# A change to a kernel

A Trainium2 kernel in raw Bass. Each change is traced through the code before it is run; then its result is given, and at the end why.

## The inputs

From the reference program:

~~~python
kernel_name = 'mk_lm_tower_d2_tok_ids768_r4_3ac4ac'
~~~

The reference program's inputs, by name, type and shape:

~~~text
x: int32 [128, 128]
L0_tok_emb: float32 [8000, 192]
L0_tok_norm_w: float32 [2, 192]
L0_tok_in_proj_w: float32 [2, 192, 768]
L0_tok_conv_w: float32 [2, 384, 1, 4]
L0_tok_conv_b: float32 [2, 384]
L0_tok_x_proj_w: float32 [2, 384, 44]
L0_tok_dt_proj_w: float32 [2, 12, 384]
L0_tok_dt_proj_b: float32 [2, 384]
L0_tok_A_log: float32 [2, 384, 16]
L0_tok_D: float32 [2, 384]
L0_tok_out_proj_w: float32 [2, 384, 192]
L0_attn_W_in: float32 [192, 768]
L0_attn_conv_w: float32 [384, 1, 4]
L0_attn_conv_b: float32 [384]
L0_attn_W_x: float32 [384, 44]
L0_attn_W_dt: float32 [12, 384]
L0_attn_b_dt: float32 [384]
L0_attn_A_log: float32 [384, 16]
L0_attn_D: float32 [384]
L0_attn_W_out: float32 [384, 192]
L0_ffn_Wqk: float32 [192, 384]
L0_ffn_bqk: float32 [384]
L0_ffn_Wv: float32 [3, 192, 64]
L0_ffn_bv: float32 [3, 64]
L0_ffn_conv_w: float32 [64, 1, 3]
L0_ffn_conv_b: float32 [64]
L0_ffn_glob: float32 [4, 64]
L0_ffn_pos_bias: float32 [64, 64]
L0_ffn_Wg1: float32 [192, 32]
L0_ffn_bg1: float32 [32]
L0_ffn_Wg2: float32 [32, 3]
L0_ffn_bg2: float32 [3]
L0_ffn_Wp: float32 [192, 192]
L0_ffn_bp: float32 [192]
L1_attn_Wq: float32 [192, 192]
L1_attn_bq: float32 [192]
L1_attn_Wk: float32 [192, 192]
L1_attn_bk: float32 [192]
L1_attn_Wv: float32 [192, 192]
L1_attn_bv: float32 [192]
L1_attn_Wo: float32 [192, 192]
L1_attn_bo: float32 [192]
L1_ffn_in_weight: float32 [768, 192]
L1_ffn_in_bias: float32 [768]
L1_ffn_out_weight: float32 [768, 192]
~~~

## The kernel

This version passes the check below. Parts that the changes do not touch are left out, as marked.

~~~python
from contextlib import ExitStack
import concourse.bass as bass
from concourse import mybir
F32, BF16 = mybir.dt.float32, mybir.dt.bfloat16
U32 = mybir.dt.uint32
ALU, ACT, AX = mybir.AluOpType, mybir.ActivationFunctionType, mybir.AxisListType
P = 128
EPS = 1e-5
MASKED = 3.0e38
LARGEST_LOG = 80.0
LEAST_RATE, ENDLESS = 1.0e-30, 200.0
EXP_SET = "natural_log_exp_and_others"
DVE_LINKS = (140, 156)
# ... lines 14 to 33 stand in the diff
GATE, GATE_COPY, GATE2, TOP, TOP_EXP = 8, 9, 10, (12, 15, 19), (14, 18)
QK, QK_COPY = (13, 14, 15, 16), (14, 15, 16, 17)
EV, EV_COPY, QC = (12, 14), (13, 15), 17
UNIT, H_UNIT = 3, 3
SCORE, LEAST, EXPS, PT, PT_COPY, AV, AV_OVER = 18, 19, 20, 24, 25, 26, 28
# ... lines 39 to 45 left out
def upto(i, per, k):
    value = i * per + k
    return max(value, 0) if isinstance(value, int) else value
class Silent:
    def wait_ge(self, *_):
        return self
    def matmul(self, *_, **__):
        return self
    def transpose(self, *_, **__):
        return self
    def then_inc(self, *_):
        return self
def tower(nc, A, out, scratch):
    B, T = 128, 128
    V_, C = A["emb"].shape
    SEQS = 4
    S = 2
    ROUNDS = B // (SEQS * S)
    N = SEQS * T
    KC, CH = 96, C // 96
    DI = A["out_w"].shape[1]
    MB = DI // P
    L = 3
    NS = A["A_log"].shape[2]
    R = A["dt_w"].shape[1]
    XD = R + 2 * NS
    SLOTS = S * L
    assert NS * MB == BEATS
    E, HD = 3, 64
    H, DH, HG = 12, 16, 4
    HGS = H // HG
    HID_ = A["ffn_wi"].shape[1]
    FB = HID_ // P
    UNITS = 4
    GATHER = 16 * SEQS
# ... lines 81 to 90 stand in the diff
        def sb(name, shape, dt=F32):
            return ctx.enter_context(nc.sbuf_tensor(name, shape, dt))
        def sem(name):
            return ctx.enter_context(nc.semaphore(name))
        in_w = sb("in_w", [KC, L, CH, 2 * DI])
        norm_w = sb("norm_w", [KC, 2, CH])
        conv_w = sb("conv_w", [P, L, MB, 4])
        conv_b = sb("conv_b", [P, L, MB])
# ... lines 99 to 101 left out
        decay = sb("decay", [P, L, MB, NS])
# ... lines 103 to 106 left out
        gate1_w = sb("gate1_w", [KC, CH, 32])
        gate1_b = sb("gate1_b", [32, 1])
# ... lines 109 to 117 left out
        k_w = sb("k_w", [KC, CH, H, 32])
        q_b = sb("q_b", [P, HGS])
        k_b = sb("k_b", [P, HGS])
        v_w = sb("v_w", [KC + 1, CH, H, DH + 1])
        o_w = sb("o_w", [KC + 1, CH, C])
        ffn_wi = sb("ffn_wi_sb", [KC, CH, HID_])
        ffn_bi = sb("ffn_bi_sb", [P, FB])
        ffn_wo = sb("ffn_wo_sb", [P, FB, C])
        ident = sb("ident", [P, P])
        identb = sb("identb", [P, P], BF16)
        causal = sb("causal", [P, SEQS, P], BF16)
        ones = sb("ones", [1, P])
# ... lines 130 to 135 stand in the diff
        gate = [sb(f"gate{s}", [P, MB, N]) for s in range(S)]
        w = [sb(f"w{s}", [P, MB, N]) for s in range(S)]
# ... lines 138 to 144 stand in the diff
        ht = [sb(f"ht{s}", [P, SEQS, C]) for s in range(S)]
        fetched = sb("fetched", [P, SEQS, C])
        stats = sb("stats", [P, 2, SEQS, 6])
        mean_var = sb("mean_var", [P, 2, SEQS, 2])
        var = sb("var", [P, 2, SEQS])
# ... lines 150 to 154 left out
        qk = sb("qk", [P, 2 * HGS, N])
        vv = sb("vv", [P, SEQS, H * (DH + 1)])
        mixed = sb("mixed", [P, SEQS, C])
        t_xT = sb("t_xT", [KC + 1, CH, N])
# ... lines 159 to 165 left out
        g1 = qk[0:32, 5, :]
# ... lines 167 to 169 left out
        dA = [ctx.enter_context(nc.psum_tensor(f"dA{x}", [P, 512], F32)) for x in range(DECAYS)]
        y_sum = [ctx.enter_context(nc.psum_tensor(f"y_sum{d}", [P, 512], F32)) for d in range(MB)]
        outputs = ctx.enter_context(nc.psum_tensor("outputs", [P, 512], F32))
        small = outputs[:, 264:324].rearrange("p (x b e) -> p x b e", b=SEQS, e=E)
        bank = [ctx.enter_context(nc.psum_tensor(f"side{x}", [P, 512], F32)) for x in range(SIDE)]
        loaded, ids_loaded, gathered, stored, bc_stored = map(sem, ("loaded", "ids_loaded", "gathered", "stored", "bc_stored"))
        bw_loaded = [sem(f"bw_loaded{x}") for x in range(ROWS)]
        cw_loaded = [sem(f"cw_loaded{x}") for x in range(ROWS)]
        consts, consts_dve, log_a_capped, log_a, set_up, diag_set, rows_ready, rows_picked = map(
            sem, ("consts", "consts_dve", "log_a_capped", "log_a", "set_up", "diag_set", "rows_ready", "rows_picked"))
        gate_pool, gate_dve, gate_sp = map(sem, ("gate_pool", "gate_dve", "gate_sp"))
        full = [sem(f"full{x}") for x in range(SIDE)]
        free = [sem(f"free{x}") for x in range(SIDE)]
        exp_ready, in_ready, scanned, first_weighed, weighed, summed = map(
            sem, ("exp_ready", "in_ready", "scanned", "first_weighed", "weighed", "summed"))
        y_free, h_moved, h_copied = map(sem, ("y_free", "h_moved", "h_copied"))
        stat_ready, var_ready, root_ready, rstd_ready, xn_ready = map(
            sem, ("stat_ready", "var_ready", "root_ready", "rstd_ready", "xn_ready"))
        tap_ready, u_ready, gate_ready, soft_ready, w_ready, delta_set = map(
            sem, ("tap_ready", "u_ready", "gate_ready", "soft_ready", "w_ready", "delta_set"))
        t_stat, t_var, t_root, t_rstd, t_xn = map(sem, ("t_stat", "t_var", "t_root", "t_rstd", "t_xn"))
        top_in, top_out, top_done, qc_ready, least_ready, hid_ready, out_full, out_free = map(
            sem, ("top_in", "top_out", "top_done", "qc_ready", "least_ready", "hid_ready", "out_full", "out_free"))
        dve_link, act_link, pool_link = map(sem, ("dve_link", "act_link", "pool_link"))
        weights = [
            (in_w[:, 0:2], A["in_w"].rearrange("l (k p) n -> p l k n", p=KC)),
            (in_w[:, 2], A["in_w2"].rearrange("(k p) n -> p k n", p=KC)),
            (norm_w[:], A["norm_w"].rearrange("l (k p) -> p l k", p=KC)),
            (conv_w[:, 0:2], A["conv_w"].rearrange("l (m p) o k -> p l m (o k)", p=P)),
            (conv_w[:, 2], A["conv_w2"].rearrange("(m p) o k -> p m (o k)", p=P)),
# ... lines 200 to 233 left out
        for to, name in ((q_w, "Wq"), (k_w, "Wk")):
# ... lines 235 to 237 left out
        for to, name in ((q_b, "bq"), (k_b, "bk")):
# ... lines 239 to 254 left out
        def group_of(k):
            return k // SLOTS, k % SLOTS % S, k % SLOTS // S
        def tail_at(part, k, beat):
            if k == 5:
                return (0, 0, beat - TAIL0) if part != "last" and beat >= TAIL0 else None
            if part == "first" or k < 0:
                return None
            return (-1, 0, k * BEATS + BEATS - TAIL0 + beat) if k < 2 else (-1, 1, (k - 2) * BEATS + beat)
        def units(beat, at, count):
            x, off = divmod(beat - at, UNIT if count == E else H_UNIT)
            return x if off == 0 and 0 <= x < count else None
        def ahead(k, beat, lead):
            return (k, beat + lead) if beat + lead < BEATS else (k + 1, beat + lead - BEATS)
        def behind(k, beat, lag):
# ... lines 269 to 281 stand in the diff
            if key in places[part]:
                k = places[part][key]
            else:
                before_ = "first" if part == "first" else "loop"
                k = places[before_][(key[0] + 1,) + key[1:]] - per
            return start + k
        def bank_of(part, i, key):
            n = fill_no(part, i, key)
            return n % SIDE, upto(0 if part == "first" else i, fills["loop"] // SIDE, n // SIDE + 1)
        def last_in_banks(part, i, keys, own=None):
            latest = {}
            for n in [fill_no(part, i, key) for key in keys] + ([] if own is None else [fill_no(part, i, own) - SIDE]):
                if part != "first" or n >= 0:
                    latest[n % SIDE] = max(latest.get(n % SIDE, n), n)
            return [(x, upto(0 if part == "first" else i, fills["loop"] // SIDE, n // SIDE + 1)) for x, n in sorted(latest.items())]
        parts = (("first", -1, SLOTS), ("loop", 0, SLOTS), ("last", 0, 5))
        def tensor_program(pe, part, i, numbering=False):
            place = places[part]
            count = [0]
            def fill(name, after=()):
                if numbering:
                    place[name] = fills[part]
                    fills[part] += 1
                    return bank[0], full[0]
                for x, value in last_in_banks(part, i, after, name):
                    pe.wait_ge(free[x], value)
                x, _ = bank_of(part, i, name)
                return bank[x], full[x]
            def turn(name, src, after=()):
                tile, filled = fill(name, after)
# ... lines 312 to 314 left out
                ins.then_inc(filled, 1)
            def from_xT(name, src, weight, m, after=()):
                tile, filled = fill(name, after)
                for k in range(CH):
                    ins = pe.matmul(tile[0:m, :], weight(k), src[0:KC, k, :], start=k == 0, stop=k == CH - 1)
                ins.then_inc(filled, 1)
            def to_tokens(name, src, weight, p, cols=C, after=()):
                tile, filled = fill(name, after)
                for b in range(2 * p, 2 * p + 2):
                    to = tile[:, (b % 2) * cols:(b % 2 + 1) * cols]
# ... lines 325 to 327 left out
                ins.then_inc(filled, 1)
            def scan_sums(k, beat):
# ... lines 330 to 332 left out
                _, s, l = group_of(k)
# ... lines 334 to 337 left out
                if m < DW:
                    pe.wait_ge(first_weighed, upto(i, SLOTS * NS * DW, (k * NS + n) * DW + m + 1))
                else:
                    pe.wait_ge(weighed, upto(i, SLOTS * NS * PW, (k * NS + n) * PW + m - DW + 1))
                pe.matmul(y_sum[m][:, :], ident[:, :], state[n % HRS][:, m, :], start=False, stop=n == NS - 1
                          ).then_inc(summed, 1)
            def post(k, beat):
                _, s, l = group_of(k - 1)
                if beat in OUT:
                    p = OUT.index(beat)
                    pe.wait_ge(y_free, upto(i, SLOTS * MB, k * MB))
                    tile, filled = fill((0, k, "out", p))
                    for b in range(2 * p, 2 * p + 2):
                        for m in range(MB):
                            ins = pe.matmul(tile[:, (b % 2) * C:(b % 2 + 1) * C], gate[s][:, m, b * T:(b + 1) * T],
                                            out_w[:, l, m, :], start=m == 0, stop=m == MB - 1)
                    ins.then_inc(filled, 1)
            def before(k, beat):
                k += 1
                r, s, l = group_of(k)
                name = (r, k % SLOTS)
# ... lines 359 to 366 stand in the diff
                    pe.wait_ge(u_ready, upto(i, SLOTS, k + 1))
                    tile, filled = fill(name + ("x",))
                    for m in range(MB):
                        ins = pe.matmul(tile[0:XD, :], x_w[:, l, m, :], u[:, m, :], start=m == 0, stop=m == MB - 1)
                    ins.then_inc(filled, 1)
                if beat in DT:
                    m = DT.index(beat)
                    tile, filled = fill(name + ("dt", m), [name + ("x",)])
                    pe.matmul(tile[:, :], dt_w[:, l, m * P:(m + 1) * P], x_dbl[0:R, :], start=True, stop=True
                              ).then_inc(filled, 1)
# ... lines 377 to 381 left out
            def turned(name, x):
                return [name + ("xT", x, k) for k in range(CH)]
            def attend(name, beat, t, count, at_score, at_pt, at_av, scores, width, t0):
                a = units(beat, at_score, count)
                if a is not None:
                    scores(a)
                a = units(beat, at_pt, count)
                if a is not None:
                    tile, filled = fill(name + ("pT", t0 + a), [name + ("score", t0 + a)])
                    for b in range(SEQS):
                        ins = pe.transpose(tile[:, b * P:(b + 1) * P], probs[(t0 + a) % 2][:, b, :], ident[:, :])
# ... lines 393 to 399 stand in the diff
                            pe.wait_ge(free[x_], value)
                    if a == 0 and count == E:
                        pe.wait_ge(top_done, upto(i, 2, t + 1))
                    if a % at_once == 0:
                        pe.wait_ge(out_free, upto(i, 2 * OUTPUTS, t * OUTPUTS + x + 1))
                    for b in range(SEQS):
                        at = a % at_once * SEQS + b
                        ins = pe.matmul(outputs[:, at * width:(at + 1) * width], probsT[(t0 + a) % 2][:, b, :],
                                        vv[:, b, a * width:(a + 1) * width], start=True, stop=True)
                    if a % at_once == at_once - 1:
                        ins.then_inc(out_full, 1)
# ... lines 411 to 424 stand in the diff
                    from_xT(name + ("qk", m), t_xT, lambda k: qk_w[:, k, first:first + parts_], parts_)
                if beat in EV:
                    to_tokens(name + ("v", EV.index(beat)), t_xT, lambda p, k: ev_w[0:p, k, :, :].rearrange("p e d -> p (e d)"), EV.index(beat), E * (HD + 1))
                def scores(e):
                    if e == 0:
                        pe.wait_ge(qc_ready, upto(i, 2, t + 1))
                    tile, filled = fill(name + ("score", e), [name + ("v", p) for p in range(2)] + [name + ("qk", m) for m in range(4)])
                    pe.matmul(tile[:, :], identb[:, :], causal[:, :, :].rearrange("p b k -> p (b k)"),
                              start=True, stop=False, skip_group_check=True)
                    q_, k_ = ((qc[0:HD], k01[0:HD]), (q01[HD:P], k01[HD:P]), (q2[0:HD], k2[0:HD]))[e]
                    for b in range(SEQS):
                        at = slice(b * T, (b + 1) * T)
                        ins = pe.matmul(tile[:, at], q_[:, at], k_[:, at], start=False, stop=True, skip_group_check=True)
# ... lines 438 to 444 stand in the diff
                    to_tokens(name + ("proj", p), t_xT, lambda p_, k: ep_w[0:p_, k, :], p, after=[name + ("yT", k) for k in range(CH)])
            def heads(name, beat, t):
                norm_turned(name, 1, beat, t)
                if beat in Q:
                    x = Q.index(beat)
                    g, weight = x % HGS, (q_w, k_w)[x // HGS]
                    from_xT(name + ("q", x), t_xT, lambda k: weight[:, k, g * HG:(g + 1) * HG, :].rearrange("p h c -> p (h c)"), P,
                            turned(name, 1))
                if beat in V:
                    to_tokens(name + ("v1", V.index(beat)), t_xT, lambda p, k: v_w[0:p, k, :, :].rearrange("p h c -> p (h c)"), V.index(beat), H * (DH + 1))
                def scores(a):
                    rows_, g = slice(32 * (a % HG), 32 * (a % HG) + 32), a // HG
                    tile, filled = fill(name + ("score", E + a), [name + ("v1", p) for p in range(2)] + [name + ("q", x) for x in range(2 * HGS)])
# ... lines 458 to 460 left out
                    ins.then_inc(filled, 1)
                attend(name, beat, t, H, H_SCORE, H_PT, H_AV, scores, DH + 1, E)
                if beat in HYT:
                    pe.wait_ge(out_free, upto(i, 2 * OUTPUTS, (t + 1) * OUTPUTS + 1))
# ... lines 465 to 468 left out
            def mlp(name, beat, t):
# ... lines 470 to 473 left out
                if beat in FFN:
                    p = FFN.index(beat)
                    pe.wait_ge(hid_ready, upto(i, 2, t + 1))
                    tile, filled = fill(name + ("ffn", p))
# ... lines 478 to 481 left out
                    ins.then_inc(filled, 1)
# ... lines 483 to 500 left out
        for part in places:
# ... lines 502 to 508 left out
        def _(pe):
# ... lines 510 to 515 left out
            tensor_program(pe, "last", ROUNDS)
        def sync_program(sp, part, i):
            def wait_free(*keys):
                for x, value in last_in_banks(part, i, keys):
                    sp.wait_ge(free[x], value)
                    sp.sem_inc(gate_sp, 1)
            def load_inputs(k, n):
                _, s, _ = group_of(k)
# ... lines 524 to 527 left out
                sp.wait_ge(in_ready, upto(i, SLOTS * BEATS, (row + 1 - ROWS) * MB))
                sp.sem_inc(gate_sp, 1)
                sp.dma_start(bw[row % ROWS][:, :], scratch[s:s + 1, 0, n, :].broadcast_to([P, N])).then_inc(bw_loaded[row % ROWS], 16)
            def load_outputs(k, n):
                _, s, _ = group_of(k)
                row = k * NS + n
                sp.wait_ge(first_weighed, upto(i, SLOTS * NS * DW, (row + 1 - ROWS) * DW))
                sp.sem_inc(gate_sp, 1)
                sp.wait_ge(weighed, upto(i, SLOTS * NS * PW, (row + 1 - ROWS) * PW))
                sp.sem_inc(gate_sp, 1)
                sp.dma_start(cw[row % ROWS][:, :], scratch[s:s + 1, 1, n, :].broadcast_to([P, N])).then_inc(cw_loaded[row % ROWS], 16)
            for name_, first, last in parts:
                if name_ != part:
                    continue
                for k in range(first, last):
                    for beat in range(BEATS):
                        for load, early in ((load_inputs, LEAD + 5), (load_outputs, 3)):
                            k_, x = ahead(k, beat, early)
                            if part != "last" and k_ >= 0 and x % MB == 0:
                                load(k_, x // MB)
                        if part != "last" and beat == STORE:
                            r, s, _ = group_of(k + 1)
# ... lines 550 to 552 left out
                        if at is not None and at[2] - ML == OUTPUT:
                            r, s, _ = at
# ... lines 555 to 557 left out
        def _(sp):
            sp.sem_inc(stored, 16)
            sp.dma_start(ids, A["ids"]).then_inc(ids_loaded, 16)
            for to, src in weights:
                sp.dma_start(to, src).then_inc(loaded, 16)
            sp.wait_ge(consts_dve, 1)
            for to, src in padded:
                sp.dma_start(to, src).then_inc(loaded, 16)
# ... lines 566 to 571 left out
            for x in range(ROWS):
                sp.wait_ge(bw_loaded[x], 16 * len(range(x, SLOTS * ROUNDS * NS + 3, ROWS)))
                sp.wait_ge(cw_loaded[x], 16 * len(range(x, SLOTS * ROUNDS * NS + 1, ROWS)))
        def pool_program(pool, part, i):
# ... lines 576 to 591 left out
            def make_input(k, x):
                _, s, _ = group_of(k)
# ... lines 594 to 597 left out
                if m == 0:
                    pool.wait_ge(bw_loaded[row % ROWS], upto(i, 16 * SLOTS * NS // ROWS, 16 * (row // ROWS + 1)))
                pool.wait_ge(summed, upto(i, SLOTS * BEATS, k * BEATS + x + 1 - HRS * MB))
                pool.tensor_tensor(state[n % HRS][:, m, :], w[s][:, m, :], bw[row % ROWS][:, :], ALU.mult).then_inc(in_ready, 1)
            def weigh(k, x):
                n, m = divmod(x, MB)
                row = k * NS + n
                if m == DW:
                    pool.wait_ge(cw_loaded[row % ROWS], upto(i, 16 * SLOTS * NS // ROWS, 16 * (row // ROWS + 1)))
                pool.wait_ge(scanned, upto(i, SLOTS * BEATS, k * BEATS + x + 1))
                pool.tensor_tensor(state[n % HRS][:, m, :], state[n % HRS][:, m, :], cw[row % ROWS][:, :], ALU.mult
                                   ).then_inc(weighed, 1)
# ... lines 610 to 648 left out
            for name_, first, last in parts:
                if name_ != part:
                    continue
                for k in range(first, last):
                    for beat in range(BEATS):
                        k_, x = ahead(k, beat, LEAD)
                        if part != "last" and k_ >= 0:
                            make_input(k_, x)
                        k_, x = behind(k, beat, 2)
# ... lines 658 to 668 left out
        def _(pool):
# ... lines 670 to 698 left out
        def scalar_program(act, part, i):
# ... lines 700 to 705 left out
            def take(name):
                x, value = bank_of(part, i, name)
                act.wait_ge(full[x], value)
                return bank[x], free[x]
            def emptied(*names):
                for x, value in last_in_banks(part, i, names):
                    act.wait_ge(free[x], value)
            def copy(name, to, parts_=P, func=ACT.Copy, cols=N, **how):
                tile, freed = take(name)
                act.activation(to, tile[0:parts_, 0:cols], func, **how).then_inc(freed, 1)
            def wait_decays_bank(k, what):
                k, kind, x = bank_before(k, what)
                n, m = divmod(x, MB)
                if kind == "soft":
                    act.wait_ge(delta_set, upto(i, SLOTS * MB, (k + 1) * MB + x + 1))
                elif m < DW:
                    act.wait_ge(first_weighed, upto(i, SLOTS * NS * DW, (k * NS + n) * DW + m + 1))
                else:
                    act.wait_ge(scanned, upto(i, SLOTS * BEATS, k * BEATS + x + 1))
            def decays(k, x):
                _, s, l = group_of(k)
                n, m = divmod(x, MB)
                if n == 0:
                    act.wait_ge(delta_set, upto(i, SLOTS * MB, (k + 1) * MB))
                wait_decays_bank(k, ("scan", x))
                act.activation(decays_bank(k, ("scan", x))[:, :], delta[s][:, m, :], ACT.Exp, scale=decay[:, l, m, n:n + 1]).then_inc(exp_ready, 1)
            def soften(k, m):
                _, s, _ = group_of(k + 1)
                wait_decays_bank(k, ("soft", m))
                if m:
                    act.wait_ge(delta_set, upto(i, SLOTS * MB, (k + 1) * MB + m))
                e = decays_bank(k, ("soft", m))
                link(act.activation(e[:, :], spare[:, m, :], ACT.Exp, scale=-1.0))
                act.activation(w[s][:, m, :], e[:, :], ACT.Ln, bias=1.0)
                act.activation(spare[:, m, :], e[:, :], ACT.Copy, bias=1.0, scale=-0.5).then_inc(soft_ready, 1)
            def set_delta(k, m):
                _, s, l = group_of(k + 1)
                act.wait_ge(w_ready, upto(i, SLOTS * MB, (k + 1) * MB + m + 1))
                to = delta[s][:, m, :].rearrange("p (b t) -> p b t", t=T)
                act.activation(to[:, :, 0], endless[:, l * MB + m:l * MB + m + 1].broadcast_to([P, SEQS]), ACT.Copy)
# ... lines 746 to 750 left out
            def normalise(x, rms, to, src):
                for b in range(SEQS):
                    if rms:
                        ins = act.activation(to[:, b, :], src[:, b, :], ACT.Copy, scale=rstd[:, x, b:b + 1])
                    else:
                        ins = act.activation(to[:, b, :], src[:, b, :], ACT.Identity, scale=rstd[:, x, b:b + 1],
                                             bias=shift[:, x, b:b + 1])
                return ins
            def before(k, beat):
# ... lines 760 to 765 left out
                if beat == NORM_X:
                    act.wait_ge(rstd_ready, upto(i, SLOTS, k + 1))
                    act.wait_ge(in_ready, upto(i, SLOTS * BEATS, (k - 1) * BEATS))
                    normalise(0, l < 2, xn[s], h[s] if l else fetched).then_inc(xn_ready, 1)
                    if l == 0:
                        act.wait_ge(h_moved, upto(i, SLOTS, k - 1))
                        act.activation(h[s][:, :, :], fetched[:, :, :], ACT.Copy).then_inc(h_copied, 1)
                if beat in TURNED:
                    kk = TURNED.index(beat)
# ... lines 775 to 792 stand in the diff
                    copy(name + ("x",), x_dbl[:, :], XD)
                if beat in DT_COPY:
                    m = DT_COPY.index(beat)
                    tile, freed = take(name + ("dt", m))
                    act.activation(delta[s][:, m, :], tile[:, :], ACT.Relu, bias=dt_b[:, l, m:m + 1])
                    act.activation(spare[:, m, :], tile[:, :], ACT.Abs, bias=dt_b[:, l, m:m + 1]).then_inc(freed, 1)
                if beat + 2 in SOFT:
                    m = SOFT.index(beat + 2)
                    emptied(name + ("dt", m))
# ... lines 802 to 812 left out
            def values(name, p, cols):
                tile, freed = take(name + (p,))
                act.activation(vv[:, 2 * p:2 * p + 2, 0:cols], tile[:, 0:2 * cols].rearrange("p (b c) -> p b c", b=2),
                               ACT.Copy).then_inc(freed, 1)
            def attend(name, beat, count, at_exps, at_copy, t, t0):
                a = units(beat, at_exps, count)
                if a is not None:
                    tile, freed = take(name + ("score", t0 + a))
                    act.wait_ge(least_ready, upto(i, 2 * TAIL_UNITS, t * TAIL_UNITS + t0 + a + 1))
                    for b in range(SEQS):
                        ins = act.activation(probs[(t0 + a) % 2][:, b, :], tile[:, b * P:(b + 1) * P], ACT.Exp,
                                             bias=least[:, (t0 + a) % UNITS, b:b + 1], scale=-1.0)
                    ins.then_inc(freed, 1)
                a = units(beat, at_copy, count)
                if a is not None:
                    copy(name + ("pT", t0 + a), probsT[(t0 + a) % 2][:, :, :].rearrange("p b k -> p (b k)"))
# ... lines 829 to 835 stand in the diff
                    act.activation(small[:, 2 * x], small[:, 2 * x], ACT.Exp).then_inc(top_out, 1)
                if beat in QK_COPY:
                    m = QK_COPY.index(beat)
                    to, parts_ = ((q01, P), (k01, P), (q2, HD), (k2, HD))[m]
                    copy(name + ("qk", m), to[0:parts_, :], parts_, ACT.Identity, bias=qk_b[0:parts_, m:m + 1],
                         scale=1.0 if m % 2 else -(HD ** -0.5))
                if beat in EV_COPY:
                    values(name + ("v",), EV_COPY.index(beat), E * (HD + 1))
                attend(name, beat, E, EXPS, PT_COPY, t, 0)
                if beat in YT_COPY:
                    kk = YT_COPY.index(beat)
                    copy(name + ("yT", kk), t_xT[0:KC, kk, :], KC)
            def heads(name, beat, t):
                norm_turned(name, 1, beat, t)
                if beat in Q_COPY:
                    x = Q_COPY.index(beat)
                    g = x % HGS
                    copy(name + ("q", x), qk[:, x, :], P, ACT.Identity, bias=(q_b, k_b)[x // HGS][:, g:g + 1],
                         scale=1.0 if x // HGS else -(DH ** -0.5))
# ... lines 855 to 860 left out
            def mlp(name, beat, t):
                norm_turned(name, 2, beat, t)
                if beat in HID_COPY:
                    m = HID_COPY.index(beat)
                    copy(name + ("hid", m), hid[:, m, :], P, ACT.Identity, bias=ffn_bi[:, m:m + 1])
                if beat == GELU:
                    emptied(*[name + ("hid", m) for m in range(FB)])
                    act.activation(hid[:, :, :], hid[:, :, :], ACT.Gelu).then_inc(hid_ready, 1)
                    act.preload_act_table_set(EXP_SET)
            for name_, first, last in parts:
                if name_ != part:
                    continue
                for k in range(first, last):
# ... lines 874 to 882 stand in the diff
                        if at is not None:
                            r, s, beat_ = at
                            t = 2 * r + s
                            experts((r, s), beat_ - EX, t)
# ... lines 887 to 890 left out
        def _(act):
            act.wait_ge(loaded, LOADED)
            act.wait_ge(log_a_capped, 1)
            act.activation(decay[:, :, :, :], decay[:, :, :, :], ACT.Exp).then_inc(log_a, 1)
# ... lines 895 to 901 left out
        def vector_program(dve, part, i):
# ... lines 903 to 908 left out
            def take(name):
                x, value = bank_of(part, i, name)
                dve.wait_ge(full[x], value)
                return bank[x], free[x]
            def emptied(*names):
                for x, value in last_in_banks(part, i, names):
                    dve.wait_ge(free[x], value)
            def scan(k, beat):
                n, m = divmod(beat, MB)
                to = state[n % HRS][:, m, :]
                dve.wait_ge(in_ready, upto(i, SLOTS * BEATS, k * BEATS + beat + 1))
                dve.wait_ge(exp_ready, upto(i, SLOTS * BEATS, k * BEATS + beat + 1))
                tile = decays_bank(k, ("scan", beat))
                dve.tensor_tensor_scan(out=tile[:, :] if m < DW else to, data0=tile[:, :], data1=to, initial=0.0,
                                       op0=ALU.mult, op1=ALU.add).then_inc(scanned, 1)
            def weigh(k, n, m):
                row = k * NS + n
                tile = decays_bank(k, ("scan", n * MB + m))
                if m == 0:
                    dve.wait_ge(cw_loaded[row % ROWS], upto(i, 16 * SLOTS * NS // ROWS, 16 * (row // ROWS + 1)))
                dve.wait_ge(scanned, upto(i, SLOTS * BEATS, k * BEATS + n * MB + m + 1))
                dve.tensor_tensor(state[n % HRS][:, m, :], tile[:, :], cw[row % ROWS][:, :], ALU.mult
                                  ).then_inc(first_weighed, 1)
            def add_to(to, before_, tile, p):
                return dve.tensor_tensor(to[:, 2 * p:2 * p + 2, :], before_[:, 2 * p:2 * p + 2, :],
                                         tile[:, 0:2 * C].rearrange("p (b c) -> p b c", b=2), ALU.add)
            def post(k, beat):
                r, s, l = group_of(k - 1)
                if beat in Y:
                    d = Y.index(beat)
                    if d == 0:
                        dve.wait_ge(gate_ready, upto(i, SLOTS, k))
                    dve.wait_ge(summed, upto(i, SLOTS * BEATS, k * BEATS - MB + d + 1))
                    dve.tensor_tensor(gate[s][:, d, :], y_sum[d][:, :], gate[s][:, d, :], ALU.mult).then_inc(y_free, 1)
                if beat in RES:
# ... lines 944 to 948 left out
                    tile, freed = take((0, k, "out", p))
                    add_to(ht[s] if l == 2 else h[s], h[s], tile, p).then_inc(freed, 1)
# ... lines 951 to 961 left out
            def before(k, beat):
# ... lines 963 to 965 left out
                if beat in STAT:
                    half = STAT.index(beat)
# ... lines 968 to 972 left out
                if beat in CONV:
                    m = CONV.index(beat)
                    tile, freed = take(name + ("in", m))
                    x = tile[:, :].rearrange("p (b t) -> p b t", t=T)
                    acc = u[:, m, :].rearrange("p (b t) -> p b t", t=T)
                    dve.wait_ge(tap_ready, upto(i, SLOTS * MB, k * MB + m + 1))
# ... lines 979 to 984 left out
                    ins.then_inc(freed, 1)
# ... lines 986 to 993 left out
            def norm(x, beat, s):
                if beat in T_STAT:
                    half = T_STAT.index(beat)
                    ins = statistics(1, ht[s], half)
                    if half:
                        ins.then_inc(t_stat, 1)
            def attend(name, beat, t, count, at_least, at_over, t0, width, weights_=None):
                a = units(beat, at_least, count)
                if a is not None:
                    tile, _ = take(name + ("score", t0 + a))
                    dve.tensor_reduce(least[:, (t0 + a) % UNITS, :], tile[:, :].rearrange("p (b k) -> p b k", k=P), AX.X, ALU.min
                                      ).then_inc(least_ready, 1)
                a = units(beat, at_over, count)
                if a is not None:
# ... lines 1008 to 1014 stand in the diff
                            dve.wait_ge(top_done, upto(i, 2, t + 1))
                        link(dve.tensor_tensor(over, rden[:, a, :], weights_[:, :, a], ALU.mult))
                        dve.tensor_tensor(mixed[:, :, a * width:(a + 1) * width], sums[:, :, 0:width],
                                          over.unsqueeze(2).broadcast_to([P, SEQS, width]), ALU.mult).then_inc(out_free, 1)
                    elif a % TOGETHER == TOGETHER - 1:
# ... lines 1020 to 1026 stand in the diff
            def residual(name, p, s, last):
                tile, freed = take(name + (p,))
                add_to(ht[s], ht[s], tile, p).then_inc(freed, 1)
                if p == 1 and not last:
                    emptied(name + (0,), name + (1,))
            def top_two(name, beat, t):
                shifted, gates, tops, weights_ = (small[:, x] for x in range(4))
                gates_sb, left = small_sb[:, 0], small_sb[:, 1]
                most, total = small1[:, 0], small1[:, 1]
# ... lines 1036 to 1046 stand in the diff
                    link(dve.tensor_reduce(total, shifted, AX.X, ALU.add))
                    link(dve.reciprocal(total, total))
                    link(dve.tensor_tensor(gates, shifted, spread(total), ALU.mult))
                    dve.tensor_copy(gates_sb, gates)
                    link(dve.tensor_reduce(most, gates, AX.X, ALU.max))
                    dve.tensor_tensor(tops, gates, spread(most), ALU.subtract).then_inc(top_in, 1)
                if beat == TOP[2]:
# ... lines 1054 to 1064 left out
                    dve.tensor_tensor(weights_, tops, spread(total), ALU.mult).then_inc(top_done, 1)
# ... lines 1066 to 1115 left out
        def _(dve):
# ... lines 1117 to 1123 left out
            dve.sem_inc(out_free, 1)
            dve.memset(t_xT[KC:KC + 1, 0, :], 1.0).then_inc(consts_dve, 1)
# ... lines 1126 to 1134 left out
            dve.tensor_scalar(decay[:, :, :, :], decay[:, :, :, :], LARGEST_LOG, None, ALU.min).then_inc(log_a_capped, 1)
# ... lines 1136 to 1143 left out
            dve.tensor_reduce(endless[:, :], decay[:, :, :, :].rearrange("p l m n -> p (l m) n"), AX.X, ALU.min).then_inc(consts_dve, 1)
# ... lines 1145 to 1149 left out
            dve.tensor_scalar(decay[:, :, :, :], decay[:, :, :, :], LEAST_RATE, -1.0, ALU.max, ALU.mult).then_inc(set_up, 1)
# ... lines 1151 to 1170 left out
def kernel(**inputs):
# ... lines 1172 to 1177 left out
    for name, given in _INS.items():
# ... lines 1179 to 1181 left out
        A[name] = nc.dram_tensor(f"in_{name}_dram", a.shape, _mybir.dt.from_np(a.dtype), kind="ExternalInput").ap()
# ... lines 1183 to 1187 left out
~~~

## The check

Each version is built for the chip and then run in the instruction-level simulator with its race detector on. The run must end, and the outputs must be finite and agree with the reference within bounds. A version can fail by a data race, a semaphore race, a deadlock, NaN or inf, wrong values, a read of memory that it has not written, or a refusal by the build. The simulator fills memory that was never written with NaN and refuses most reads of bytes that still belong to an earlier tile.

## Change 1, to the kernel above

~~~diff
--- before.py
+++ after.py
@@ -14,20 +14,22 @@
 ACT_LINKS = (29, 30)
 POOL_LINKS = (40, 60)
 BEATS = 48
-LEAD, LAG = 2, 3
+LEAD, LAG = 3, 3
+EARLY = (2, 4, 4)
 Y = (2, 3, 4)
 OUT = (5, 6)
 RES = (6, 8)
 STAT = (8, 9)
 NORM_VAR, NORM_ROOT, NORM_STEP, NORM_X = 10, 11, 12, 13
 TURN, TURNED = (13, 14), (14, 15)
-IN, IN_COPY, CONV = (15, 17, 19, 16, 18, 20), (16, 18, 20, 17, 19, 21), (17, 19, 21)
+IN, IN_COPY, CONV = (15, 17, 19), (16, 18, 20), (17, 19, 21)
+GATES, GATES_COPY = (24, 28, 32), (25, 29, 33)
 SILU = 22
 NEXT_ROWS = 20
 XPROJ, XCOPY = 23, 24
 STORE = 27
 DT, DT_COPY = (26, 27, 29), (27, 28, 30)
-SOFT = (29, 33, 39)
+SOFT = (31, 34, 40)
 TAIL0 = 11
 T_STAT, T_VAR, T_ROOT, T_STEP, T_X, T_TURN, T_TURNED = (0, 1), 2, 3, 4, 5, (5, 6), (6, 7)
 EX, HE, ML = 0, 41, 108
@@ -81,10 +83,10 @@
     HRS, ROWS = 4, 3
     DW = 1
     PW = MB - DW
-    SIDE, DECAYS = 2, 2
+    SIDE, DECAYS, DRY = 3, 1, 3
     TAIL_UNITS = E + H
     TOGETHER = H // 2
-    OUTPUTS = E + H // TOGETHER
+    OUTPUTS = 2 + E + H // TOGETHER
     places = {"first": {}, "loop": {}, "last": {}}
     fills = {"first": 0, "loop": 0, "last": 0}
     with ExitStack() as ctx:
@@ -130,6 +132,7 @@
         rows = sb("rows", [P, B + 2 * SEQS], U32)
         rows_now = sb("rows_now", [P, SEQS], U32)
         state = [sb(f"state{x}", [P, MB, N]) for x in range(HRS)]
+        dry = [sb(f"dry{x}", [P, N]) for x in range(DRY)]
         bw = [sb(f"bw{x}", [P, N]) for x in range(ROWS)]
         cw = [sb(f"cw{x}", [P, N]) for x in range(ROWS)]
         delta = [sb(f"delta{s}", [P, MB, N]) for s in range(S)]
@@ -138,7 +141,7 @@
         u = sb("u", [P, MB, N])
         spare = sb("spare", [P, MB, N])
         x_dbl = sb("x_dbl", [XD, N])
-        xT = spare[:, :, :].rearrange("p m n -> p (m n)")[0:KC, 0:CH * N].rearrange("p (k n) -> p k n", n=N)
+        xT = sb("xT", [KC, CH, N])
         xn = [w[s][:, :, :].rearrange("p m n -> p (m n)")[:, 0:SEQS * C].rearrange("p (b c) -> p b c", c=C)
               for s in range(S)]
         h = [sb(f"h{s}", [P, SEQS, C]) for s in range(S)]
@@ -269,13 +272,20 @@
             return (k, beat - lag) if beat >= lag else (k - 1, beat - lag + BEATS)
         turns = []
         for x in range(BEATS):
-            turns += [("scan", x)] + [("soft", m) for m in range(MB) if SOFT[m] == x]
-        assert len(turns) == BEATS + MB and SLOTS * len(turns) % DECAYS == 0
+            turns += [("scan", x)] * (x % MB < DW) + [("soft", m) for m in range(MB) if SOFT[m] == x]
+        assert len(turns) == NS * DW + MB and SLOTS * len(turns) % DECAYS == 0
         def decays_bank(k, what):
+            if what not in turns:
+                n, m = divmod(what[1], MB)
+                return dry[((k * NS + n) * PW + m - DW) % DRY]
             return dA[(k * len(turns) + turns.index(what)) % DECAYS]
         def bank_before(k, what):
-            x = turns.index(what) - DECAYS
-            return (k if x >= 0 else k - 1,) + turns[x]
+            if what not in turns:
+                n, m = divmod(what[1], MB)
+                n, m = divmod((k * NS + n) * PW + m - DW - DRY, PW)
+                return n // NS, "scan", n % NS * MB + m + DW
+            k_, x = divmod(turns.index(what) - DECAYS, len(turns))
+            return (k + k_,) + turns[x]
         def fill_no(part, i, key):
             per = fills["loop"]
             start = {"first": 0, "loop": fills["first"] - per, "last": fills["first"] - per}[part]
@@ -359,8 +369,8 @@
                 if beat in TURN:
                     pe.wait_ge(xn_ready, upto(i, SLOTS, k + 1))
                     turn(name + ("xT", TURN.index(beat)), xn[s])
-                if beat in IN:
-                    m = IN.index(beat)
+                if beat in IN + GATES:
+                    m = (IN + GATES).index(beat)
                     from_xT(name + ("in", m), xT, lambda kk: in_w[:, l, kk, m * P:(m + 1) * P], P,
                             [name + ("xT", kk) for kk in range(CH)])
                 if beat == XPROJ:
@@ -393,7 +403,7 @@
                     ins.then_inc(filled, 1)
                 a = units(beat, at_av, count)
                 if a is not None:
-                    x, at_once = (a, 1) if count == E else (E + a // TOGETHER, TOGETHER)
+                    x, at_once = (2 + a, 1) if count == E else (2 + E + a // TOGETHER, TOGETHER)
                     if not numbering:
                         values = [name + ("v" if count == E else "v1", p) for p in range(2)] if a == 0 else []
                         for x_, value in last_in_banks(part, i, [name + ("pT", t0 + a)] + values):
@@ -411,14 +421,20 @@
             def experts(name, beat, t):
                 norm_turned(name, 0, beat, t)
                 if beat == GATE:
-                    from_xT(name + ("gate", 0), t_xT, lambda k: gate1_w[:, k, :], 32, turned(name, 0))
+                    if not numbering:
+                        for x, value in last_in_banks(part, i, turned(name, 0)):
+                            pe.wait_ge(free[x], value)
+                    pe.wait_ge(out_free, upto(i, 2 * OUTPUTS, t * OUTPUTS + 1))
+                    for k in range(CH):
+                        ins = pe.matmul(outputs[0:32, :], gate1_w[:, k, :], t_xT[0:KC, k, :], start=k == 0, stop=k == CH - 1)
+                    ins.then_inc(out_full, 1)
                 if beat == GATE2:
-                    tile, filled = fill(name + ("gate", 1), [name + ("gate", 0)])
+                    pe.wait_ge(out_free, upto(i, 2 * OUTPUTS, t * OUTPUTS + 2))
                     for b in range(SEQS):
-                        to = tile[:, b * E:(b + 1) * E]
+                        to = outputs[:, b * E:(b + 1) * E]
                         pe.matmul(to, g1[:, b * T:(b + 1) * T], gate2_w[:, :], start=True, stop=False)
                         ins = pe.matmul(to, ones[:, :], gate2_b[:, :], start=False, stop=True)
-                    ins.then_inc(filled, 1)
+                    ins.then_inc(out_full, 1)
                 if beat in QK:
                     m = QK.index(beat)
                     first, parts_ = ((0, P), (C, P), (P, HD), (C + P, HD))[m]
@@ -438,7 +454,7 @@
                     ins.then_inc(filled, 1)
                 attend(name, beat, t, E, SCORE, PT, AV, scores, HD + 1, 0)
                 if beat in YT:
-                    pe.wait_ge(out_free, upto(i, 2 * OUTPUTS, t * OUTPUTS + E + 1))
+                    pe.wait_ge(out_free, upto(i, 2 * OUTPUTS, t * OUTPUTS + 2 + E + 1))
                     turn(name + ("yT", YT.index(beat)), mixed)
                 if beat in PROJ:
                     p = PROJ.index(beat)
@@ -775,18 +791,23 @@
                     copy(name + ("xT", kk), xT[:, kk, :], KC)
                 if beat in IN_COPY:
                     m = IN_COPY.index(beat)
-                    if m < MB:
-                        if m == 0:
-                            act.wait_ge(summed, upto(i, SLOTS * BEATS, (k - 1) * BEATS + MB))
-                        tile, _ = take(name + ("in", m))
-                        act.activation(u[:, m, :], tile[:, :], ACT.Identity, bias=conv_b[:, l, m:m + 1],
-                                       scale=conv_w[:, l, m, 3:4]).then_inc(tap_ready, 1)
-                    else:
-                        copy(name + ("in", m), gate[s][:, m - MB, :])
+                    if m == 0:
+                        act.wait_ge(summed, upto(i, SLOTS * BEATS, (k - 1) * BEATS + MB))
+                    tile, _ = take(name + ("in", m))
+                    act.activation(u[:, m, :], tile[:, :], ACT.Identity, bias=conv_b[:, l, m:m + 1],
+                                   scale=conv_w[:, l, m, 3:4]).then_inc(tap_ready, 1)
+                if beat in GATES_COPY:
+                    m = GATES_COPY.index(beat)
+                    copy(name + ("in", MB + m), gate[s][:, m, :])
                 if beat == SILU:
-                    emptied(*[name + ("in", m) for m in range(2 * MB)])
+                    ready = [name + ("in", m) for m in range(MB)]
+                    if k:
+                        r_, s_, _ = group_of(k - 1)
+                        ready += [(r_, (k - 1) % SLOTS, "in", MB + m) for m in range(MB)]
+                    emptied(*ready)
                     act.activation(u[:, :, :], u[:, :, :], ACT.Silu).then_inc(u_ready, 1)
-                    act.activation(gate[s][:, :, :], gate[s][:, :, :], ACT.Silu).then_inc(gate_ready, 1)
+                    if k:
+                        act.activation(gate[s_][:, :, :], gate[s_][:, :, :], ACT.Silu).then_inc(gate_ready, 1)
                     act.preload_act_table_set(EXP_SET)
                 if beat == XCOPY:
                     act.wait_ge(bc_stored, upto(i, 16 * SLOTS, 16 * k))
@@ -829,7 +850,8 @@
             def experts(name, beat, t):
                 norm_turned(name, 0, beat, t)
                 if beat == GATE_COPY:
-                    copy(name + ("gate", 0), g1, 32, ACT.Relu, bias=gate1_b[:, 0:1])
+                    act.wait_ge(out_full, upto(i, 2 * OUTPUTS, t * OUTPUTS + 1))
+                    act.activation(g1, outputs[0:32, :], ACT.Relu, bias=gate1_b[:, 0:1]).then_inc(out_free, 1)
                 if beat in TOP_EXP:
                     x = TOP_EXP.index(beat)
                     act.wait_ge(top_in, upto(i, 2 * 2, t * 2 + x + 1))
@@ -874,9 +896,10 @@
                     for beat in range(BEATS):
                         if part != "last" and beat in SOFT:
                             set_delta(k, SOFT.index(beat))
-                        k_, x = ahead(k, beat, 2)
-                        if part != "last" and k_ >= 0:
-                            decays(k_, x)
+                        for m in range(MB):
+                            k_, x = ahead(k, beat, EARLY[m])
+                            if part != "last" and k_ >= 0 and x % MB == m:
+                                decays(k_, x)
                         if part != "last":
                             before(k, beat)
                         at = tail_at(part, k, beat)
@@ -1008,7 +1031,7 @@
                     if weights_ is not None:
                         sums = outputs[:, 0:SEQS * (width + 1)].rearrange("p (b c) -> p b c", b=SEQS)
                         over = rden[:, a, :]
-                        dve.wait_ge(out_full, upto(i, 2 * OUTPUTS, t * OUTPUTS + a + 1))
+                        dve.wait_ge(out_full, upto(i, 2 * OUTPUTS, t * OUTPUTS + 2 + a + 1))
                         link(dve.reciprocal(over, sums[:, :, width]))
                         over = coef[:, a, :]
                         if a == 0:
@@ -1020,7 +1043,7 @@
                         half = a // TOGETHER
                         sums = outputs[:, 0:TOGETHER * SEQS * (width + 1)].rearrange("p (a b c) -> p a b c", a=TOGETHER, b=SEQS)
                         to = mixed[:, :, half * TOGETHER * width:(half + 1) * TOGETHER * width].rearrange("p b (a c) -> p a b c", c=width)
-                        dve.wait_ge(out_full, upto(i, 2 * OUTPUTS, t * OUTPUTS + E + half + 1))
+                        dve.wait_ge(out_full, upto(i, 2 * OUTPUTS, t * OUTPUTS + 2 + E + half + 1))
                         link(dve.reciprocal(rdens[:, :, :], sums[:, :, :, width]))
                         dve.tensor_tensor(to, sums[:, :, :, 0:width], rdens[:, :, :].unsqueeze(3).broadcast_to([P, TOGETHER, SEQS, width]),
                                           ALU.mult).then_inc(out_free, 1)
@@ -1036,11 +1059,11 @@
                 def spread(x):
                     return x.unsqueeze(2).broadcast_to([P, SEQS, E])
                 if beat == TOP[0]:
-                    tile, freed = take(name + ("gate", 1))
-                    logits = tile[:, 0:SEQS * E].rearrange("p (b e) -> p b e", e=E)
+                    dve.wait_ge(out_full, upto(i, 2 * OUTPUTS, t * OUTPUTS + 2))
+                    logits = outputs[:, 0:SEQS * E].rearrange("p (b e) -> p b e", e=E)
                     link(dve.tensor_reduce(most, logits, AX.X, ALU.max))
-                    dve.tensor_tensor(shifted, logits, spread(most), ALU.subtract).then_inc(freed, 1)
-                    emptied(name + ("gate", 1))
+                    dve.tensor_tensor(shifted, logits, spread(most), ALU.subtract).then_inc(out_free, 1)
+                    dve.wait_ge(out_free, upto(i, 2 * OUTPUTS, t * OUTPUTS + 3))
                     dve.sem_inc(top_in, 1)
                 if beat == TOP[1]:
                     dve.wait_ge(top_out, upto(i, 2 * 2, t * 2 + 1))
~~~

### Trace

1. Hunks in order.
 - Constants: `LEAD` 2→3, new `EARLY = (2, 4, 4)`, `IN` cut to three beats, `GATES`/`GATES_COPY` added, `SOFT` (31, 34, 40).
 - Banks: `SIDE, DECAYS, DRY = 3, 1, 3`, `OUTPUTS` becomes 2 + E + 2 = 7.
 - SBUF: `dry` tiles; `xT` gets its own buffer instead of aliasing `spare`.
 - `turns`, `decays_bank`, `bank_before`: m = 0 scans and softs on dA, m = 1, 2 on dry.
 - PE: input fills split; AV indices shifted by 2; gate matmuls go to `outputs` with `out_full`/`out_free`; YT wait shifted.
 - ACT: gate copies late, gate Silu one slot later, `g1` from `outputs`, decays issued with `EARLY[m]`.
 - DVE: `out_full` values +2, logits from `outputs`.

2. PSUM space. dA 1, y_sum 3, outputs 1, side 3: eight banks of 2 KiB, the same as 2+3+1+2 before. It fits. The new SBUF tiles are 3 × 2 KiB of dry and the xT rows of 2 KiB per kk. The total cannot be formed from the printed lines.

3. Does the dA ring index remain consistent? NS = 48/3 = 16, so `turns` holds 16 + 3 = 19 entries, and `NS * DW + MB` is 19. DECAYS = 1 makes the second assertion trivial. Soft 31 falls after scan 30, soft 34 after scan 33, soft 40 after scan 39. ACT issues scan 30 at beat 28, soft at 29, scan 33 at 31, soft at 32, scan 36 at 34, scan 39 at 37, soft at 38. The issue order equals the turn order, so each one waits for its true predecessor.

4. Is the dry ring right? The index is (k·16+n)·2 + m−1, modulo 3; one round has 192 uses, a multiple of 3. For x = 4 (n=1, m=1) the index is 2; minus 3 is −1, giving k = −1, n = 15, m = 1+DW = 2, scan 47. Its wait is `scanned`, the right release, since for m ≥ DW the scan's out is `to` and the tile is only read. The WAR side closes at `act.wait_ge(scanned, ...)`.

5. Now the forward side: what tells DVE that a decay tile is written? `scan` has `dve.wait_ge(exp_ready, upto(i, SLOTS * BEATS, k * BEATS + beat + 1))`. That is a count, and it names tile `beat` only if ACT emits the exponentials in order of x. ACT now runs
 `for m in range(MB): k_, x = ahead(k, beat, EARLY[m])`, with `x % MB == m`.
 By hand, from outer k = −1:
 - beat 44: m0 x=46 of k=−1, skipped; m1 and m2 see x=0, no match.
 - beat 45: m1, x = 1, matches: decays(0, 1). Count 1.
 - beat 46: m0, x = 0: decays(0, 0). Count 2. m2, x = 2: decays(0, 2). Count 3.
 - beat 47: x = 1 for m0, x = 3 for m1 and m2: nothing.
 - k = 0, beat 0: m1, x = 4. Count 4.
 - beat 1: m0, x = 3, count 5; m2, x = 5, count 6.
 - beat 3: x = 7, count 7. Beat 4: x = 6, count 8; x = 8, count 9.
 The order is 1, 0, 2, 4, 3, 5, 7, 6, 8 and so on.

6. Match with the waits. scan(0, 0) waits for 1: the increment of decays(0, 1) meets it, but scan 0 reads dA[0], written by decays(0, 0), the second increment. scan(0, 3) waits for 4: met by decays(0, 4), while dA is written for x = 3 by the fifth. A middle trip: scan 24 waits for 25; x = 25 is issued at beat 21, x = 24 at beat 22, so again x = 25 supplies the 25th. At the end: x = 46 at beat 42, x = 45 at beat 43, scan 45 waits for 46, met by x = 46. Every m = 0 scan is short by one; m = 1 and m = 2 scans are covered, since the count x+1 then comes after their own tile.

7. Does something else order the m = 0 write before the scan? `in_ready` comes from Pool's `make_input`, which waits for `bw_loaded`, `summed` and, for n = 0, `w_ready`, none following that exponential. The side-bank `full`/`free` waits do not name this exponential. DVE's in-order queue cannot order an ACT write. For scan 3 in particular, decays 4 uses a dry tile and can finish and raise the count to 4 before decays 3 starts. Moreover decays 3 is released only once DVE has weighed tile 0, so the write sits close beside scan 3, which reads the bank and writes it in place (`out=tile[:, :] if m < DW`). The Trainium skill's PSUM page also says ScalarE writing a bank while VectorE reads it in the same quadrant is a collision error, not an arbitration. The suspicion becomes a finding: an unordered access pair on dA[0].

8. Gate Silu shift. The inner k Silu handles gate[s_] of slot k−1 and gives count k; `post` waits for `gate_ready` k, for slot k−1. `emptied(*ready)` covers that slot's copies at beats 25, 29, 33. For loop k = 1 the key (0, 0, "in", ..) resolves through `places["loop"][(1, 0, ...)] - per`. Consistent.

9. xT reuse. PE reads xT until beat 32; ACT rewrites it at 14 and 15 of the next slot after `take` of a later PE fill, and the tensor-engine page says matmuls complete in program order. gate[s] overwritten at beat 25 is behind OUT's reads at 5 and 6 by the same argument.

10. `outputs` chain. The seed of one meets t·7+1 for GATE; ACT's `g1` gives +2 for GATE2; DVE's shifted gives +3, which the first AV waits for as x = 2. DVE waits for t·7+2, then +2+a+1. YT at t·7+6 and HYT at (t+1)·7+1 match three and seven releases. Logits and `small` share the bank, but the writer and reader there are one engine with `link`.

11. The fill count per loop must be divisible by 3; left-out lines that may hold the guard are not visible. No judgement rests on it.

12. Weighing: the riskiest place is the m = 0 scan, whose counting wait is met by the m = 1 exponential issued one beat earlier. It recurs every third beat from scan 0 on. No printed deadlock precedes it. Wrong values could follow, but the race detector should meet the unordered dA access first. The increments all come from ACT in queue order, so this is a data race rather than an ambiguous semaphore. Forecast: it fails as a data race on dA.

Verdict before the run: it fails with a data race (chance of passing: 5 in 100).

### Result

The version failed with a data race.

~~~text
PsumBankConflict: PSUM bank conflict (core 0): DVE READ(dA0) and the earlier Activation WRITE(dA0) both use PSUM bank 0, partitions 0-31, and nothing orders them: the earlier instruction is Activation instruction #41 and engine DVE is only synchronized with Activation instructions through #40.
Prior Instruction I-11062 : ACT Activation wait:S[first_weighed]>=0 out=[dt.float32@dA0_set:[[512, 128], [1, 512]]] in=[dt.float32@delta0_set:[[1536, 128], [1, 512]], 0, dt.float32@decay_set:[[144, 128], [1, 1]], 0] func=ActivationFunctionType.Exp  update:S[exp_ready]++1
Current Instruction I-15035 : DVE TensorScalarPtr wait:S[exp_ready]>=1 out=[dt.float32@dA0_set:[[512, 128], [1, 512]]] in=[dt.float32@dA0_set:[[512, 128], [1, 512]], 0, dt.float32@state0_set:[[1536, 128], [1, 512]]] op0=AluOpType.mult reverse0=False op1=AluOpType.add reverse1=False apply_transpose=False is_tensor_scalar_addr=False is_scalar_tensor_tensor=True is_tensor_tensor_scan=True negate_second_output=False  update:S[scanned]++1
~~~

## Trying a fix

Steps 5 and 6 found this fault. Activation #40 is decays(0, 1), whose increment satisfies DVE's `exp_ready>=1`; #41 writes `dA0` and gives the second. The `m = 0` scan must count one further increment. Changing its wait keeps `EARLY` and both rings.

~~~diff
--- before.py
+++ after.py
@@ -941,5 +941,5 @@
                 to = state[n % HRS][:, m, :]
                 dve.wait_ge(in_ready, upto(i, SLOTS * BEATS, k * BEATS + beat + 1))
-                dve.wait_ge(exp_ready, upto(i, SLOTS * BEATS, k * BEATS + beat + 1))
+                dve.wait_ge(exp_ready, upto(i, SLOTS * BEATS, k * BEATS + beat + 1 + (m < DW)))
                 tile = decays_bank(k, ("scan", beat))
                 dve.tensor_tensor_scan(out=tile[:, :] if m < DW else to, data0=tile[:, :], data1=to, initial=0.0,
~~~

The issue order is 1, 0, 2, 4, 3, 5 up to 46, 45, 47, so `x + 2` names every `m = 0` exponential, and `x + 1` still covers the other two. The new wait could deadlock only if DVE weighed tile `x - 3` after scan `x`; the old two-bank ring already needed that weighing earlier. Left-out lines, the side-bank count modulo 3 and the moved gates could still hide a second fault. A pass is likely. Chance of passing: 82 in 100.

The patched version passed the check.

The run confirms that the count for each `m = 0` scan closes the race; the patched version was not run on a chip. It cures the fault. "could deadlock only if DVE weighed tile `x - 3` after scan `x`" is false: tile 33's bank predecessor is soft 31, released through `delta_set`. The other hunks passed only together, and no other place needs mending.

## Why change 1 failed

A count names a producer only in the order of the increments; this comes from the code. In the passing kernel `ahead(k, beat, 2)` issued one exponential per beat in order of x, which made the old count exact. On a chip nothing would hold the scan behind the write, so it could read old data or meet the PSUM collision of step 7.

The trace in hindsight. The forecast was right. Steps 5 and 6 decided it; their order 1, 0, 2, 4, 3, 5, 7, 6, 8 and the cases of scans 0, 3, 24 and 45 recount correctly.

Step 10 is false twice. "match three and seven releases": YT's t·7+6 is the seed plus five releases in that t (`g1`, `shifted`, three expert tiles); seven holds for HYT. "the writer and reader there are one engine": ACT also reads and writes `small` through `act.activation(small[:, 2 * x], ...)`, ordered by `top_in` and `top_out`, and PE writes the logits.

Step 11 rested on left-out lines. The patched version settles its doubt and the open space sum of step 2 as far as the check goes. No second fault was named, and none showed.

To carry over. When a change alters the order in which one engine's queue issues the compute instructions that raise a counting semaphore, write out the new issue order and check for each consumer that the increment reaching its wait value comes from its own tile's producer or a later one in that queue, or that some other wait orders that producer before the consumer.
